# A change to a kernel

A Trainium2 kernel in raw Bass. Each change is traced through the code before it is run; then its result is given, and at the end why.

## The inputs

From the reference program:

~~~python
kernel_name = 'mk_adaln_d1_jaxref_r4_555c22'
~~~

The reference program's inputs, by name, type and shape:

~~~text
L0_attn_x: float32 [4, 512, 512]
L0_attn_Wq: float32 [512, 2048]
L0_attn_bq: float32 [2048]
L0_attn_Wk: float32 [512, 2048]
L0_attn_bk: float32 [2048]
L0_attn_Wv: float32 [512, 2048]
L0_attn_bv: float32 [2048]
L0_attn_Wo: float32 [2048, 512]
L0_attn_bo: float32 [512]
L0_ffn_gate_weight: float32 [8, 512]
L0_ffn_w_gate: float32 [8, 352, 512]
L0_ffn_w_up: float32 [8, 352, 512]
L0_ffn_w_down: float32 [8, 512, 352]
L0_ffn_sw_gate: float32 [704, 512]
L0_ffn_sw_up: float32 [704, 512]
L0_ffn_sw_down: float32 [512, 704]
L0_c: float32 [4, 512]
L0_wmod: float32 [512, 3072]
~~~

## The kernel

This version passes the check below. Parts that the changes do not touch are left out, as marked.

~~~python
from contextlib import ExitStack
import numpy as np
import concourse.bass as bass
from concourse import mybir
F32 = mybir.dt.float32
F32R = mybir.dt.float32r
I32 = mybir.dt.int32
U32 = mybir.dt.uint32
ALU = mybir.AluOpType
ACT = mybir.ActivationFunctionType
AX_X = mybir.AxisListType.X
P = 128
D = 512
DC = D // P
B = 4
T = 512
TT = T // P
NT = B * TT
N = B * T
H = 16
# ... lines 21 to 36 left out
SCALE = float(1.0 / np.sqrt(np.float32(P)))
# ... lines 38 to 63 left out
    }
    flat = np.concatenate([np.asarray(rows[name], np.float32) for name, _ in COEFS])
    return np.ascontiguousarray(np.broadcast_to(flat, (P, COEF_W)))
def adaln_layer(nc, x, wq, bq, wk, bk, wv, bv, wo, bo, gate_t, wexp, c_t, wmod, ident_in, causal_in,
                tri_in, coef_in, out):
    ctx = ExitStack()
    with ctx:
        def sem(name):
            return ctx.enter_context(nc.semaphore(name))
        def sbuf(scope, name, shape, dt=F32):
# ... lines 74 to 80 stand in the diff
        rows_d = dram("ffn_rows", (N + NSLOT * P, D))
        y_d = dram("slot_results", (NSLOT * P, D))
        bank = [ctx.enter_context(nc.psum_tensor(f"bank{i}", [P, T], F32)) for i in range(8)]
        ident = sbuf(ctx, "ident", [P, P])
        causal = sbuf(ctx, "causal", [P, P])
        bq_c = sbuf(ctx, "bq_c", [P, H])
        bk_c = sbuf(ctx, "bk_c", [P, H])
        bv_c = sbuf(ctx, "bv_c", [P, H])
        modc = sbuf(ctx, "modc", [P, 2, DC, B])
        zero = sbuf(ctx, "zero", [P, D])
        bo_b = sbuf(ctx, "bo_b", [P, D])
        acc = sbuf(ctx, "acc", [P, NT, D])
# ... lines 93 to 100 left out
        acc_cols = acc[:, :, :].rearrange("p t d -> p (t d)")
        stage = [acc_cols[:, s * DC * D:(s + 1) * DC * D].rearrange("p (c n) -> p c n", c=DC) for s in range(3)]
# ... lines 103 to 107 left out
        wv_raw = sbuf(s12, "wv_raw", [P, DC, 2 * P])
# ... lines 109 to 117 left out
        c_silu = sbuf(s1, "c_silu", [P, DC, B])
        mod_row = sbuf(s1, "mod_row", [B, 2, D])
# ... lines 120 to 123 left out
        wv_hi = sbuf(s2, "wv_hi", [P, DC, 2 * P], F32R)
        wv_lo = sbuf(s2, "wv_lo", [P, DC, 2 * P], F32R)
# ... lines 126 to 193 left out
        rows_1 = sbuf(s3, "rows_1", [P, NT, D])
        s3.close()
        def cf(name, width, *dims):
            a = coef[:, COEF_AT[name]:COEF_AT[name] + width]
            return a.rearrange(*dims[0:1], **dims[1]) if dims else a
        const_ld = sem("const_ld")
        c_ld = sem("c_ld")
        stage_ld = [sem(f"stage_ld{s}") for s in range(3)]
        x_ld = sem("x_ld")
        silu_c = sem("silu_c")
# ... lines 204 to 211 stand in the diff
        mh_ok = sem("minus_half_ok")
        split_hi = sem("split_hi")
        ln_chain = sem("ln_chain")
        ln_var = sem("ln_var")
        ln_seed = sem("ln_seed")
        xn_ok = sem("xn_ok")
        tx_full = sem("tx_full")
        hf_ok = sem("h_full_ok")
        hhi_ok = sem("h_hi_ok")
        hlo_ok = sem("h_lo_ok")
# ... lines 222 to 227 left out
        wv_ld = sem("wv_ld")
        wo_ld = sem("wo_ld")
        wk_ok = sem("wk_ok")
        wv_ok = sem("wv_ok")
        wo_ok = sem("wo_ok")
        acc_ok = sem("acc_ok")
        q_ld = sem("q_ld")
        q_ok = sem("q_split")
        k_full = sem("k_full")
        k_hi_ok = sem("k_hi_ok")
        k_ok = sem("k_ok")
# ... lines 239 to 260 left out
        bo_ld = sem("bo_ld")
        mods_ld = [sem(f"mods_ld{b}") for b in range(B)]
# ... lines 263 to 310 left out
        def wait_apart(eng, *waits):
            waits = [(s, v if isinstance(v, int) else eng.to_reg(v)) for s, v in waits]
            eng.wait_ge(c_ld, 16)
            for s, v in waits:
                eng.wait_ge(s, v)
        def walk_steps(eng, step):
            step(0, 0, True, False)
            with eng.Fori(0, HP - 1) as p:
# ... lines 319 to 329 left out
        out_t = out.rearrange("(t p) d -> p t d", p=P)
        rows_t = rows_d.rearrange("(t p) d -> p t d", p=P)
        y_t = y_d.rearrange("(t p) d -> p t d", p=P)
        q_v = q_d.rearrange("b j p t -> p b j t")
        loads = [("mod", 0), ("mod", 1)] + [("wq", g) for g in range(4)] + [("mod", m) for m in range(2, 6)]
        load_at = {what: i for i, what in enumerate(loads)}
        def stage1_over(eng):
            eng.wait_ge(q_full, B * H)
            eng.wait_ge(hlo_ok, NT)
# ... lines 339 to 345 stand in the diff
            sp.dma_start(x_in, x_t[:, 0:TT, :]).then_inc(x_ld, 16)
            for i, (kind, m) in enumerate(loads[:-1]):
                if i == 2:
                    sp.dma_start(ident[:, :], ident_in).then_inc(const_ld, 16)
                    sp.dma_start(causal[:, :], causal_in).then_inc(const_ld, 16)
                    sp.dma_start(bq_c[:, :], bq).then_inc(const_ld, 16)
                    sp.dma_start(bk_c[:, :], bk).then_inc(const_ld, 16)
                    sp.dma_start(bv_c[:, :], bv).then_inc(const_ld, 16)
                if i >= 3:
                    was, k = loads[i - 3]
                    if was == "mod":
                        sp.wait_ge(mod_full, k + 1)
                    else:
# ... lines 359 to 368 stand in the diff
            sp.dma_start(wo_raw[:, :, :], wo_v[:, 0:2, :]).then_inc(wo_ld, 16)
            def q_rows(b, more):
                if more:
                    sp.wait_ge(tx_full, b * TT + TT)
                    sp.dma_start(x_in, x_t[:, bass.ds((b + 1) * TT, TT), :]).then_inc(x_ld, 16)
                for j in range(H):
                    sp.wait_ge(q_ev, b * H + (j + 1))
                    sp.dma_start(q_v[:, bass.ds(b, 1), j, :], q_out[:, j % 4, :].unsqueeze(1))\
                      .then_inc(q_st[j % 4], 16)
                    if not more and j == H // 2:
# ... lines 379 to 385 stand in the diff
            i = len(loads) - 1
            sp.dma_start(stage[i % 3], wmod_v[:, :, 5 * D:6 * D]).then_inc(stage_ld[i % 3], 16)
            for m in range(2, 5):
                store_mod(m)
            q_rows(B - 1, False)
            stage1_over(sp)
            def load_q(p, b):
                sp.dma_start(q_raw[:, :, :], q_v[:, b, :, bass.ds(p * 64, 64)]).then_inc(q_ld, 16)
            load_q(0, 0)
            for s in range(2):
                sp.dma_start(ch_raw[:, s, :], wexp[:, s * CH:(s + 1) * CH]).then_inc(ch_ld[s], 16)
            slots = rows_d[N:, :].rearrange("(a p) d -> p a d", p=P)
            sp.wait_ge(zero_ok, 1)
# ... lines 399 to 405 stand in the diff
                sp.dma_start(xr[:, :, :], x_t[:, b * TT:(b + 1) * TT, :]).then_inc(xr_ld, 16)
            def store_h2(b):
                sp.wait_ge(h2_ok, b * TT + TT)
                sp.dma_start(rows_t[:, b * TT:(b + 1) * TT, :], h2[:, :, :]).then_inc(h2_st, 16)
            def step(p, b, first, last):
                n = p * B + b
                tail = b - 1 if isinstance(p, int) and p == HP - 1 else -1
                if tail == 2:
                    sp.wait_ge(wk_ok, HP)
# ... lines 415 to 417 left out
                if not last:
                    sp.wait_ge(q_ok, n * 2 + 2)
                    load_q(p if b < B - 1 else p + 1, (b + 1) % B)
                if b == 2:
                    sp.dma_start(slots[:, bass.ds(p * (NSLOT // HP), NSLOT // HP), :],
                                 zero[:, :].unsqueeze(1).to_broadcast([P, NSLOT // HP, D])).then_inc(zero_st, 16)
                if b == 1 and not (isinstance(p, int) and p == HP - 1):
# ... lines 425 to 427 left out
                    sp.wait_ge(wv_ok, p + 1)
                    sp.dma_start(wv_raw[:, :, :], wv_v[:, :, bass.ds(nxt, 2 * P)]).then_inc(wv_ld, 16)
# ... lines 430 to 432 left out
                    c, s = n * 4 + q, q % 2
                    sp.wait_ge(ch_ok, c + 1)
                    sp.dma_start(wx_hi_d[:, bass.ds(c * CH, CH)], ch_hi[:, s, :].bitcast(F32)).then_inc(ch_st[s], 16)
                    sp.dma_start(wx_lo_d[:, bass.ds(c * CH, CH)], ch_lo[:, s, :].bitcast(F32)).then_inc(ch_st[s], 16)
                    if not (last and q >= 2):
                        sp.dma_start(ch_raw[:, s, :], wexp[:, bass.ds((c + 2) * CH, CH)]).then_inc(ch_ld[s], 16)
                    if tail >= 0 and q == 1:
                        load_mods(tail)
                        load_xr(tail)
# ... lines 442 to 448 stand in the diff
                sp.wait_ge(ch_st[s], 16 * NCH)
            def load_w(e, s):
                sp.dma_start(w_hi[:, s * WE:(s + 1) * WE].bitcast(F32), wx_hi_d[:, e * WE:(e + 1) * WE]).then_inc(w_ld[s], 16)
                sp.dma_start(w_lo[:, s * WE:(s + 1) * WE].bitcast(F32), wx_lo_d[:, e * WE:(e + 1) * WE]).then_inc(w_ld[s], 16)
            for k, (at, end) in enumerate(((WG, WU), (WU, WD), (WD, WE))):
                sp.dma_start(w_hi[:, at:end].bitcast(F32), wx_hi_d[:, E * WE + at:E * WE + end]).then_inc(we_ld[k], 16)
                sp.dma_start(w_lo[:, at:end].bitcast(F32), wx_lo_d[:, E * WE + at:E * WE + end]).then_inc(we_ld[k], 16)
            load_xr(3)
            load_mods(3)
# ... lines 458 to 484 left out
            def store_y(r, s):
                sp.wait_ge(y_ev, r + 1)
                sp.dma_start(y_t[:, bass.ds(r, 1), :], y_sb[:, s, :].unsqueeze(1)).then_inc(y_st[s], 16)
# ... lines 488 to 500 left out
        def _(pool):
# ... lines 502 to 510 left out
            q_nat_hi = q_hi[:, :, :].rearrange("p h (r j) -> p h r j", j=H)
            q_nat_lo = q_lo[:, :, :].rearrange("p h (r j) -> p h r j", j=H)
            q_in = q_raw[:, :, :].rearrange("p j (h r) -> p h r j", h=2)
# ... lines 514 to 516 left out
                    pool.tensor_copy(hi, raw).then_inc(split_hi, 1)
                    pool.wait_ge(split_hi, base + (k + 1))
                    pool.tensor_tensor(lo, raw, hi.bitcast(F32), ALU.subtract).then_inc(done, 1)
            SPB = [7, 6, 7, 7]
            SPP = sum(SPB)
            def base_of(p, b):
                done = 4 + sum(SPB[:b])
                if isinstance(p, int) and p == HP - 1 and b == B - 1:
                    done -= 1
                return p * SPP + done
# ... lines 527 to 535 stand in the diff
                pool.wait_ge(mods_ld[b], 16)
                pool.tensor_tensor(a, a, mods[:, b, 0:1, :].to_broadcast([P, TT, D]), ALU.mult).then_inc(x1_scaled, 1)
                pool.wait_ge(x1_scaled, b + 1)
                pool.wait_ge(xr_ld, b * 16 + 16)
                pool.tensor_tensor(a, a, xr[:, :, :], ALU.add).then_inc(x1_ok, 1)
            def c_seed_of(b):
                pool.wait_ge(c_var, b + 1)
                pool.tensor_tensor(rs0[:, :], ve[:, :], mh[:, :], ALU.pow).then_inc(c_seed, 1)
            def step(p, b, first, last):
                n = p * B + b
# ... lines 546 to 549 left out
                for h in range(2):
                    if not last:
                        run([(q_in[:, h], q_nat_hi[:, h], q_nat_lo[:, h],
                                    [(q_ld, n * 16 + 32), (s_full, n * 6 + (3 * h + 3))], q_ok)], base + k)
# ... lines 554 to 575 left out
                if b == 3 and not at_end:
                    run([(wv_raw[:, :, :], wv_hi[:, :, :], wv_lo[:, :, :],
                                [(wv_ld, p * 16 + 32), (v_full, n * 2 + 2)], wv_ok)], base + k)
# ... lines 579 to 583 left out
            def add_y(t, n, s):
                wait_apart(pool, (y_gb, n + 1))
                pool.tensor_tensor(acc[:, bass.ds(t, 1), :], acc[:, bass.ds(t, 1), :], y_sb[:, s, :].unsqueeze(1),
                                   ALU.add).then_inc(y_add, 1)
# ... lines 588 to 641 left out
        def _(act):
            act.wait_ge(c_ld, 16)
            act.activation(c_silu[:, :, :], c_in[:, :, :], ACT.Silu).then_inc(silu_c, 1)
            for g in range(4):
                i = load_at["wq", g]
                act.wait_ge(stage_ld[i % 3], 16 * (i // 3 + 1))
                act.activation(wq_hi[:, :, g * D:(g + 1) * D], stage[i % 3], ACT.Copy).then_inc(wq_hi_ok, 1)
                if g == 0:
                    for i in range(TT):
                        act.wait_ge(hf_ok, i + 1)
                        act.activation(h_hi[:, 0:DC, i * P:(i + 1) * P], h_full[:, i % 2], ACT.Copy)\
                           .then_inc(hhi_ok, 1)
            act.wait_ge(const_ld, 5 * 16)
            def q_rows(b, more, first):
                for j in range(H):
# ... lines 657 to 661 left out
                    if more and j >= 11 and j < 15:
                        i = j - 11
                        wait_apart(act, (hf_ok, b * TT + (TT + i + 1)))
                        act.activation(h_hi[:, bass.ds((b + 1) * DC, DC), i * P:(i + 1) * P], h_full[:, i % 2],
                                       ACT.Copy).then_inc(hhi_ok, 1)
            q_rows(0, True, True)
            with act.Fori(1, B - 1) as b:
                q_rows(b, True, False)
            q_rows(B - 1, False, False)
            stage1_over(act)
            def k_part(p, n, h):
                wait_apart(act, (k_full, n * 2 + (h + 1)))
                act.activation(k_hi[:, h, :], bank[h][:, :], ACT.Identity,
# ... lines 675 to 683 stand in the diff
                    h, rows = i // 3, S_PARTS[i % 3]
                    if i % 3 == 0 and not first:
                        act.wait_ge(pt_full, n * 6 + (3 * h - 3))
                    act.wait_ge(s_neg, n * 6 + (i + 1))
                    for r in rows:
                        at = ROW_AT[r] - ROW_AT[rows[0]]
                        ins = act.activation(prob[:, h, ROW_AT[r]:ROW_AT[r] + (r + 1) * P],
                                             bank[2 + i % 2][:, at:at + (r + 1) * P], ACT.Exp,
                                             bias=neg_max[:, h, r:r + 1], scale=SCALE,
                                             accum_out=row_sum[:, h, r:r + 1])
                    ins.then_inc(s_exp, 1)
                def v_part(g):
                    if g == 0 and not first:
                        act.wait_ge(o_full, n * 2)
                    act.wait_ge(v_full, n * 2 + (g + 1))
                    act.activation(v_hi[:, 2 * g:2 * g + 2, :], bank[g][:, :].rearrange("p (i n) -> p i n", i=2),
                                   ACT.Copy).then_inc(v_hi_ok, 1)
                def pt_part(h, g):
                    if g == 0 and not (first and h == 0):
                        act.wait_ge(o_full, n * 2 + h)
                    act.wait_ge(pt_full, n * 6 + (3 * h + g + 1))
                    act.activation(pt_hi[:, PT_AT[g]:PT_AT[g] + PT_LEN[g]], bank[4 + g % 2][:, 0:PT_LEN[g]],
                                   ACT.Copy).then_inc(pt_hi_ok, 1)
                def o_part(h):
                    free = [(wo_full, n * TT)] if h == 0 and not first else []
                    wait_apart(act, *free, (o_full, n * 2 + (h + 1)))
# ... lines 710 to 720 stand in the diff
                    k_part(pn, n + 1, 0)
                pt_part(0, 2)
                o_part(0)
                for g in range(3):
                    pt_part(1, g)
# ... lines 726 to 731 stand in the diff
                act.wait_ge(xt_full, n + 1)
                act.activation(xt_hi[:, s], bank[2][:, :].rearrange("p (c n) -> p c n", c=DC), ACT.Copy)\
                   .then_inc(xt_hi_ok, 1)
            def load_xin(m, s, tile):
                act.dma_start(xin[:, s, :].unsqueeze(1), rows_t[:, bass.ds(tile, 1), :]).then_inc(xin_ld[s], 16)
            def load_hidden(m, s, batch=None):
                if batch is not None:
                    wait_apart(act, (h2_st, batch * 16 + 16))
                load_xin(m, s, m)
            def job(n, s, prev, nxt, load="again", batch=None):
# ... lines 742 to 751 left out
                elif load == "again":
# ... lines 753 to 755 left out
            def ht_part(m):
                act.wait_ge(ht_full, m + 1)
                for f in range(FC):
                    ins = act.activation(ht_hi[0:FK[f], f, :], bank[3][0:FK[f], f * P:(f + 1) * P], ACT.Copy)
                ins.then_inc(ht_hi_ok, 1)
            def y_part(m, s):
# ... lines 762 to 764 left out
                act.activation(y_sb[:, s, :], bank[4 + s][:, :], ACT.Copy).then_inc(y_ev, 1)
# ... lines 766 to 802 left out
            for t in range(NT):
                act.wait_ge(g_ld[t], 32)
                act.activation(rows_0[:, t, :], rows_0[:, t, :], ACT.Copy, scale=top_w[:, 0, t:t + 1])\
                   .then_inc(f_w1, 1)
        @block.tensor
        def _(pe):
# ... lines 809 to 816 left out
            def mod_piece(m):
                i = load_at["mod", m]
                pe.wait_ge(stage_ld[i % 3], 16 * (i // 3 + 1))
                if m >= 1:
                    pe.wait_ge(mod_ev, m)
                for c in range(DC):
                    ins = pe.matmul(bank[6][0:B, :], c_silu[:, c, :], stage[i % 3][:, c, :],
                                    start=(c == 0), stop=(c == DC - 1))
                ins.then_inc(mod_full, 1)
            def transposes(b, i):
                pe.wait_ge(xn_ok, b * TT + (i + 1))
                if not (isinstance(b, int) and b == 0 and i < 2):
                    pe.wait_ge(hf_ok, b * TT + (i - 1))
                for c in range(DC):
# ... lines 831 to 847 stand in the diff
                def hidden(h, c):
                    return h[:, bass.ds(b * DC + c, 1), :].rearrange("p a t -> p (a t)")
                pe.wait_ge(hlo_ok, b * TT + TT)
                for j in range(H):
                    if first and j % 4 == 0:
                        pe.wait_ge(wq_ok, j // 4 + 1)
                    if not (first and j < 4):
                        pe.wait_ge(q_ev, b * H + (j - 3))
                    mm3(bank[j % 4][:, :],
# ... lines 857 to 860 left out
                    if not more and j == H // 2 - 1:
                        mod_piece(5)
# ... lines 863 to 865 left out
            for m in range(2, 5):
                mod_piece(m)
            q_rows(B - 1, False, False)
            pe.wait_ge(q_ev, B * H)
            pe.wait_ge(mod_ev, 6)
# ... lines 871 to 893 left out
            def step(p, b, first, last):
                n = p * B + b
                def scores(i):
                    h, rows = i // 3, S_PARTS[i % 3]
                    if i % 3 == 0:
                        pe.wait_ge(k_ok, n * 2 + (h + 1))
                        pe.wait_ge(q_ok, n * 2 + (h + 1))
# ... lines 901 to 903 left out
                        w = (r + 1) * P
                        at = ROW_AT[r] - ROW_AT[rows[0]]
                        dst = bank[2 + i % 2][:, at:at + w]
                        for k, (a, m) in enumerate(((q_hi, k_hi), (q_hi, k_lo), (q_lo, k_hi))):
                            ins = pe.matmul(dst, a[:, h, r * P:w], m[:, h, 0:w], start=(k == 0), stop=(k == 2))
                    ins.then_inc(s_full, 1)
                def values(t):
                    g, i = t // 2, t % 2
                    if i == 0:
# ... lines 913 to 918 stand in the diff
                               for c in range(DC)])
                    if i == 1:
                        ins.then_inc(v_full, 1)
                def turn(h, groups):
                    if groups[0] == 0:
                        pe.wait_ge(p_ok, n * 6 + (3 * h + 3))
                    for g in groups:
                        blocks = PT_GROUPS[g]
                        if not (first and h == 0 and g < 2):
                            pe.wait_ge(pt_ok, n * 6 + (3 * h + (1 if g == 2 else 0)))
                        for k, at in blocks:
                            for r in range(k, TT):
                                ins = pe.transpose(
                                    bank[4 + g % 2][:, at + (r - k) * P:at + (r - k + 1) * P],
                                    prob[:, h, ROW_AT[r] + k * P:ROW_AT[r] + (k + 1) * P], ident[:, :])
# ... lines 934 to 943 left out
                            vals = slice(h * P, (h + 1) * P)
                            for q, (a, m) in enumerate(((v_hi, pt_hi), (v_hi, pt_lo), (v_lo, pt_hi))):
                                ins = pe.matmul(bank[6 + h][:, k * P:T], a[:, k, vals], m[:, cols],
                                                start=(k == 0 and q == 0), stop=(g == 2 and q == 2))
                    ins.then_inc(o_full, 1)
                def project(i):
                    if not first:
                        free = [(k_ok, n * 2 + 1), (k_ok, n * 2 + 2), (wo_add, n * TT - 3), (wo_add, n * TT - 2)][i]
                        out_tile(n - 1, p if b > 0 else p - 1, i, free)
# ... lines 953 to 958 stand in the diff
                project(1)
                scores(2)
# ... lines 961 to 972 stand in the diff
                next_keys(1, (0,))
                weigh(0)
                turn(1, (0, 1))
                next_keys(1, range(1, DC - 1))
                turn(1, (2,))
                weigh(1)
                next_keys(1, (DC - 1,))
            walk_steps(pe, step)
            out_tile(NIT - 1, HP - 1, 0, (v_ok, 2 * NIT - 1))
# ... lines 982 to 987 left out
            def turn_rows(n, s, count):
# ... lines 989 to 991 left out
                for c in range(DC):
                    ins = pe.transpose(bank[2][:, c * P:(c + 1) * P], xin[:, s, c * P:(c + 1) * P], ident[:, :])
# ... lines 994 to 1014 left out
            def turn_mid(m, s):
# ... lines 1016 to 1018 left out
                for f in range(FC):
                    ins = pe.transpose(bank[3][0:FK[f], f * P:(f + 1) * P],
                                       h_mid[:, s, f * P:f * P + FK[f]], ident[:, :])
# ... lines 1022 to 1072 left out
            def routed(j, first, last):
                for k in range(2):
# ... lines 1075 to 1081 left out
                    else:
# ... lines 1083 to 1085 left out
                        elif k == 0 and isinstance(j, int) and j == 1:
# ... lines 1087 to 1094 left out
                routed(j, False, False)
            routed(NSLOT // 2 - 1, False, True)
            turn_mid(NJ - 1, 1)
            down(NJ - 1, 1, read(0, NSLOT - 1, 1) * WE, (y_ev, NSLOT - 2))
        @block.vector
        def _(dve):
            dc = [0]
            def link(ins):
                dc[0] += 1
                ins.then_inc(dchain, 1)
# ... lines 1105 to 1117 stand in the diff
                    link(dve.tensor_tensor(mod_a[:, :], mod_a[:, :], src, ALU.max))
                    link(dve.tensor_scalar(mod_a[:, :], mod_a[:, :], 0.25, None, ALU.max))
                    link(dve.tensor_scalar(mod_s[:, :], src, 0.0, 2.0, ALU.is_ge, ALU.mult))
                    dve.scalar_tensor_tensor(out=dst, in0=mod_s[:, :], scalar=-1.0, in1=mod_a[:, :],
                                             op0=ALU.add, op1=ALU.mult).then_inc(mod_ev, 1)
            def norm_stats(b, base):
                wait_apart(dve, (x_ld, b * 16 + 16))
                k = [0]
                def chain(ins):
                    k[0] += 1
# ... lines 1128 to 1135 left out
                dve.tensor_scalar(ve[:, :], mv[:, :, 1], EPS, None, ALU.add).then_inc(ln_var, 1)
# ... lines 1137 to 1139 left out
                chain(dve.tensor_scalar(nt1[:, :], nt2[:, :], -0.5, 1.5, ALU.mult, ALU.add))
# ... lines 1141 to 1145 left out
            def modulate(b, i, first):
# ... lines 1147 to 1149 left out
                for c in range(DC):
                    ins = dve.tensor_scalar(h_full[:, i % 2, c, :], bank[4 + i % 2][:, c * P:(c + 1) * P],
                                            modc[:, 1, c, bass.ds(b, 1)], modc[:, 0, c, bass.ds(b, 1)],
                                            ALU.mult, ALU.add)
                ins.then_inc(hf_ok, 1)
            def h_low(b, i):
                dve.wait_ge(hhi_ok, b * TT + (i + 1))
                to = (slice(None), bass.ds(b * DC, DC), slice(i * P, (i + 1) * P))
                dve.tensor_tensor(h_lo[to], h_full[:, i % 2], h_hi[to].bitcast(F32), ALU.subtract)\
                    .then_inc(hlo_ok, 1)
            def wq_low(g):
                i = load_at["wq", g]
                dve.wait_ge(wq_hi_ok, g + 1)
# ... lines 1163 to 1176 stand in the diff
                    h_low(0, i - 1)
            h_low(0, TT - 1)
            for g in range(1, 4):
                wq_low(g)
            def batch(b, first=False):
                norm_stats(b, b * LN_CHAIN)
                for i in range(TT):
                    modulate(b, i, False)
                    if i:
                        h_low(b, i - 1)
# ... lines 1187 to 1189 left out
            for m in range(2, 6):
                mod_piece(m)
            stage1_over(dve)
            def low(dst, src, hi, bias, done):
                if bias is None:
                    dve.tensor_tensor(dst, src, hi.bitcast(F32), ALU.subtract).then_inc(done, 1)
                else:
                    dve.scalar_tensor_tensor(out=dst, in0=src, scalar=bias, in1=hi.bitcast(F32),
                                             op0=ALU.add, op1=ALU.subtract).then_inc(done, 1)
            def k_part(p, n, h):
                dve.wait_ge(k_hi_ok, n * 2 + (h + 1))
                low(k_lo[:, h, :], bank[h][:, :], k_hi[:, h, :], bk_c[:, bass.ds(p * 2 + h, 1)], k_ok)
            k_part(0, 0, 0)
            k_part(0, 0, 1)
            def step(p, b, first, last):
                n = p * B + b
                def maxima(i):
                    h, rows = i // 3, S_PARTS[i % 3]
                    dve.wait_ge(s_full, n * 6 + (i + 1))
                    if len(rows) == 2:
                        diag = bank[2 + i % 2][:, 0:3 * P].rearrange("p (k n) -> p k n", k=3)[:, 0:3:2, :]
                        mask = causal[:, :].unsqueeze(1).to_broadcast([P, 2, P])
# ... lines 1212 to 1214 left out
                    dve.tensor_tensor(diag, diag, mask, ALU.add).then_inc(s_mask, 1)
# ... lines 1216 to 1235 left out
                def v_part(g):
                    dve.wait_ge(v_hi_ok, n * 2 + (g + 1))
                    low(v_lo[:, 2 * g:2 * g + 2, :], bank[g][:, :].rearrange("p (i n) -> p i n", i=2),
                        v_hi[:, 2 * g:2 * g + 2, :], None, v_ok)
                def pt_part(h, g):
                    dve.wait_ge(pt_hi_ok, n * 6 + (3 * h + g + 1))
                    cols = slice(PT_AT[g], PT_AT[g] + PT_LEN[g])
                    low(pt_lo[:, cols], bank[4 + g % 2][:, 0:PT_LEN[g]], pt_hi[:, cols], None, pt_ok)
                def o_part(h):
                    dve.wait_ge(o_hi_ok, n * 2 + (h + 1))
                    low(o_lo[:, h, :], bank[6 + h][:, :], o_hi[:, h, :], bv_c[:, bass.ds(p * 2 + h, 1)], o_ok)
                def add(i):
                    if not first:
                        add_out(n - 1, (b - 1) % B, i)
                def norm2(i):
# ... lines 1251 to 1256 stand in the diff
                add(1)
                maxima(2)
                normalise(0)
                add(2)
                maxima(3)
                normalise(1)
                add(3)
# ... lines 1264 to 1273 stand in the diff
                normalise(5)
                norm2(1)
                if not last:
                    k_part(pn, n + 1, 0)
                pt_part(0, 2)
                norm2(2)
                o_part(0)
                for g in range(3):
                    pt_part(1, g)
                norm2(3)
                o_part(1)
# ... lines 1285 to 1291 stand in the diff
                dve.tensor_tensor(acc[:, t, :], acc[:, t, :], bank[i % 2][:, :], ALU.add).then_inc(wo_add, 1)
            def c_piece(b, i):
                tiles = range(TT)
                if i == 0:
                    dve.wait_ge(x1_ok, b + 1)
                    for t in tiles:
                        ins = dve.bn_stats(stat[:, t, :], acc[:, b * TT + t, :])
                    ins.then_inc(c_chain, 1)
                elif i == 1:
                    dve.wait_ge(c_chain, b * C_CHAIN + 1)
# ... lines 1302 to 1305 left out
                    dve.tensor_scalar(ve[:, :], mv[:, :, 1], EPS, None, ALU.add).then_inc(c_var, 1)
                elif i == 2:
# ... lines 1308 to 1312 left out
                    dve.tensor_scalar(nt1[:, :], nt2[:, :], -0.5, 1.5, ALU.mult, ALU.add).then_inc(c_chain, 1)
# ... lines 1314 to 1318 left out
                if i >= 2:
                    for t in (2 * i - 4, 2 * i - 3):
                        dve.scalar_tensor_tensor(
                            out=h2[:, t, :], in0=acc[:, b * TT + t, :], scalar=mv[:, t, 0:1],
                            in1=mods[:, b, 2, :], op0=ALU.subtract, op1=ALU.mult).then_inc(c_xn, 1)
                    for t in (2 * i - 4, 2 * i - 3):
                        dve.wait_ge(c_xn, b * TT + t + 1)
                        dve.scalar_tensor_tensor(
                            out=h2[:, t, :], in0=h2[:, t, :], scalar=rstd[:, t:t + 1],
                            in1=mods[:, b, 1, :], op0=ALU.mult, op1=ALU.add).then_inc(h2_ok, 1)
# ... lines 1329 to 1349 left out
            def y_part(m, s, b):
# ... lines 1351 to 1353 left out
                dve.tensor_tensor(y_sb[:, s, :].unsqueeze(1), bank[4 + s][:, :].unsqueeze(1),
                                  gb_row(b), ALU.mult).then_inc(y_gb, 1)
            def job(n, s, prev, nxt, b_prev=None, route=False, between=None):
# ... lines 1357 to 1367 left out
                if route:
                    dve.wait_ge(lg_full, n + 1)
                    dve.tensor_copy(lg[:, bass.ds(n, 1), :], bank[6][:, 0:E].unsqueeze(1)).then_inc(lg_ok, 1)
# ... lines 1371 to 1384 left out
            def bt(a):
                return a.unsqueeze(2).to_broadcast([P, NT, E])
# ... lines 1387 to 1398 left out
            def softmax():
                dve.wait_ge(rt_exp, 1)
                link(dve.tensor_reduce(r1[:, 0, :], sc[:, :, :], AX_X, ALU.add))
# ... lines 1402 to 1406 left out
            def others():
                link(dve.scalar_tensor_tensor(out=rb[:, :, :], in0=oh1[:, :, :], scalar=-4.0,
                                              in1=sc[:, :, :], op0=ALU.mult, op1=ALU.add))
                link(dve.tensor_reduce(r1[:, 4, :], rb[:, :, :], AX_X, ALU.max))
            def second_expert():
# ... lines 1412 to 1414 left out
                dve.tensor_tensor(hot[:, :, :], oh1[:, :, :], oh2[:, :, :], ALU.add).then_inc(rt_hot, 1)
            def weights():
                link(dve.tensor_tensor(r1[:, 5, :], r1[:, 3, :], r1[:, 4, :], ALU.add))
                link(dve.tensor_scalar(r1[:, 5, :], r1[:, 5, :], 1e-20, None, ALU.add))
# ... lines 1419 to 1423 left out
            def totals():
# ... lines 1425 to 1427 left out
                link(dve.tensor_tensor_scan(cum_et[:, :, :].rearrange(flat), cf("keep", NT * E),
                                            cnt_et[:, :, :].rearrange(flat), 0.0, ALU.mult, ALU.add))
            def tiles_of():
                total = cum_et[:, :, NT - 1:NT]
                link(dve.tensor_tensor(over[:, :, :], total.to_broadcast([P, E, NT]),
                                       cf("edges", NT * E, "p (e t) -> p e t", dict(t=NT)), ALU.is_gt))
                link(dve.tensor_reduce(e1[:, 0, :], over[:, :, :], AX_X, ALU.add))
                link(dve.tensor_scalar(e1[:, 1, :], e1[:, 0, :], 1.0, None, ALU.max))
            def first_tiles():
                link(dve.tensor_tensor_scan(e1[:, 2, :], cf("one_e", E), e1[:, 1, :], 0.0, ALU.mult, ALU.add))
                link(dve.tensor_tensor(e1[:, 3, :], e1[:, 2, :], e1[:, 1, :], ALU.subtract))
                link(dve.tensor_tensor(cum_et[:, :, :], cum_et[:, :, :], cnt_et[:, :, :], ALU.subtract))
            def slots_of():
                link(dve.scalar_tensor_tensor(
                    out=over[:, :, :], in0=e1[:, 3, :].unsqueeze(2).to_broadcast([P, E, NT]), scalar=float(P),
                    in1=cum_et[:, :, :], op0=ALU.mult, op1=ALU.add))
                link(dve.tensor_tensor(slot_base[:, :, :], before, over[:, :, :].rearrange("p e t -> p t e"),
                                       ALU.add))
            def position(c):
                link(dve.tensor_tensor(ra[:, :, :], slot_base[:, :, :], (oh1, oh2)[c][:, :, :], ALU.mult))
                link(dve.tensor_reduce(r1[:, 7, :], ra[:, :, :], AX_X, ALU.add))
                link(dve.tensor_copy(pos_i[:, c, :], r1[:, 7, :]))
                dve.tensor_scalar(pos_r[:, c, :], r1[:, 7, :], float(N), None, ALU.add).then_inc(pos_ok, 1)
                dve.wait_ge(pos_ok, c + 1)
            def begun():
                tiles = cf("tiles", NSLOT * E, "p (j e) -> p j e", dict(e=E))
                first_ = e1[:, 3, :].unsqueeze(1).to_broadcast([P, NSLOT, E])
                link(dve.tensor_tensor(j_le[:, :, :], first_, tiles, ALU.is_le))
                link(dve.tensor_tensor(j_eq[:, :, :], first_, tiles, ALU.is_equal))
            def table(row):
                src, name = ((j_le, "parity"), (j_le, "even"), (j_le, "odd"),
                             (j_le, "next"), (j_eq, "load_0"), (j_eq, "load_1"))[row]
                weight = cf(name, E).unsqueeze(1).to_broadcast([P, NSLOT, E])
                link(dve.tensor_tensor(j_t[:, :, :], src[:, :, :], weight, ALU.mult))
                link(dve.tensor_reduce(j_f[:, row, :], j_t[:, :, :], AX_X, ALU.add))
# ... lines 1463 to 1492 left out
            for t in range(NT):
                a = rows_1[:, t, :]
                dve.wait_ge(f_w1, t + 1)
                dve.scalar_tensor_tensor(out=a, in0=a, scalar=top_w[:, 1, t:t + 1],
                                         in1=rows_0[:, t, :], op0=ALU.mult, op1=ALU.add).then_inc(f_w2, 1)
# ... lines 1498 to 1500 left out
                dve.tensor_tensor(a, a, acc[:, t, :], ALU.add).then_inc(f_ok, 1)
# ... lines 1502 to 1542 left out
~~~

## The check

Each version is built for the chip and then run in the instruction-level simulator with its race detector on. The run must end, and the outputs must be finite and agree with the reference within bounds. A version can fail by a data race, a semaphore race, a deadlock, NaN or inf, wrong values, a read of memory that it has not written, or a refusal by the build. The simulator fills memory that was never written with NaN and refuses most reads of bytes that still belong to an earlier tile.

## Change 1, to the kernel above

~~~diff
--- before.py
+++ after.py
@@ -74,7 +74,7 @@
             return scope.enter_context(nc.sbuf_tensor(name, shape, dt))
         def dram(name, shape, dt=F32):
             return nc.dram_tensor(name, shape, dt, kind="Internal").ap()
-        mod_d = dram("mod_rows", (B, 6 * D))
+        mod_d = dram("mod_rows", (B, 4 * D))
         q_d = dram("q_transposed", (B, H, P, T))
         wx_hi_d = dram("experts_hi", (P, NX * WE))
         wx_lo_d = dram("experts_lo", (P, NX * WE))
@@ -204,8 +204,6 @@
         mod_full = sem("mod_full")
         mod_ev = sem("mod_ev")
         mod_st = [sem("mod_st0"), sem("mod_st1")]
-        modt_full = sem("modt_full")
-        modc_ok = sem("modc_ok")
         wq_hi_ok = sem("wq_hi_ok")
         wq_ok = sem("wq_ok")
         dchain = sem("dve_chain")
@@ -339,7 +337,7 @@
             for s in q_st:
                 eng.wait_ge(s, 16 * B * H // 4)
             for s in mod_st:
-                eng.wait_ge(s, 3 * 16)
+                eng.wait_ge(s, 2 * 16)
         @block.sync
         def _(sp):
             sp.dma_start(c_in[:, :, :], c_t.rearrange("(c p) b -> p c b", p=P)).then_inc(c_ld, 16)
@@ -359,10 +357,6 @@
                         sp.wait_ge(wq_ok, k + 1)
                 src = (wmod_v if kind == "mod" else wq_v)[:, :, m * D:(m + 1) * D]
                 sp.dma_start(stage[i % 3], src).then_inc(stage_ld[i % 3], 16)
-                if i == 5:
-                    for r in range(2):
-                        sp.wait_ge(mod_ev, r + 1)
-                        sp.dma_start(mod_d[:, r * D:(r + 1) * D], mod_row[:, r, :]).then_inc(mod_st[r], 16)
             sp.dma_start(bo_b[:, :], bo.to_broadcast([P, D])).then_inc(bo_ld, 16)
             sp.dma_start(wk_raw[:, :, :], wk_v[:, :, 0:2 * P]).then_inc(wk_ld, 16)
             sp.dma_start(wv_raw[:, :, :], wv_v[:, :, 0:2 * P]).then_inc(wv_ld, 16)
@@ -379,7 +373,7 @@
                         store_mod(5)
             def store_mod(m):
                 sp.wait_ge(mod_ev, m + 1)
-                sp.dma_start(mod_d[:, m * D:(m + 1) * D], mod_row[:, m % 2, :]).then_inc(mod_st[m % 2], 16)
+                sp.dma_start(mod_d[:, (m - 2) * D:(m - 1) * D], mod_row[:, m % 2, :]).then_inc(mod_st[m % 2], 16)
             with sp.Fori(0, B - 1) as b:
                 q_rows(b, True)
             sp.wait_ge(mod_full, 3)
@@ -399,7 +393,7 @@
             def load_mods(b):
                 sp.wait_ge(v_full, (NIT - B + b) * 2 + 2)
                 sp.dma_start(mods[:, b, :, :].rearrange("p k d -> p (k d)"),
-                             mod_d[b:b + 1, 2 * D:6 * D].to_broadcast([P, 4 * D])).then_inc(mods_ld[b], 16)
+                             mod_d[b:b + 1, :].to_broadcast([P, 4 * D])).then_inc(mods_ld[b], 16)
             def load_xr(b):
                 if b:
                     sp.wait_ge(x1_ok, b)
@@ -442,7 +436,7 @@
                 if tail >= 1:
                     store_h2(tail - 1)
             for s in range(2):
-                sp.wait_ge(mod_st[s], 3 * 16)
+                sp.wait_ge(mod_st[s], 2 * 16)
             walk_steps(sp, step)
             sp.wait_ge(wo_add, NIT * TT)
             for s in range(2):
@@ -527,9 +521,9 @@
             run([(wk_raw[:, :, :], wk_hi[:, :, :], wk_lo[:, :, :], [(wk_ld, 16)], wk_ok)], 0)
             stage1_over(pool)
             run([
+                (wv_raw[:, :, :], wv_hi[:, :, :], wv_lo[:, :, :], [(wv_ld, 16)], wv_ok),
                 (q_in[:, 0], q_nat_hi[:, 0], q_nat_lo[:, 0], [(q_ld, 16)], q_ok),
-                (q_in[:, 1], q_nat_hi[:, 1], q_nat_lo[:, 1], [], q_ok),
-                (wv_raw[:, :, :], wv_hi[:, :, :], wv_lo[:, :, :], [(wv_ld, 16)], wv_ok)], 1)
+                (q_in[:, 1], q_nat_hi[:, 1], q_nat_lo[:, 1], [], q_ok)], 1)
             def c_pre(b):
                 a = acc[:, b * TT:(b + 1) * TT, :]
                 pool.wait_ge(wo_add, (NIT - B + b) * TT + TT)
@@ -675,9 +669,6 @@
                                bias=bk_c[:, bass.ds(p * 2 + h, 1)]).then_inc(k_hi_ok, 1)
             k_part(0, 0, 0)
             k_part(0, 0, 1)
-            act.wait_ge(bo_ld, 16)
-            act.activation(acc[:, :, :], bo_b[:, :].unsqueeze(1).to_broadcast([P, NT, D]), ACT.Copy)\
-               .then_inc(acc_ok, 1)
             def step(p, b, first, last):
                 n = p * B + b
                 def exps(i):
@@ -710,11 +701,19 @@
                     act.activation(o_hi[:, h, :], bank[6 + h][:, :], ACT.Identity,
                                    bias=bv_c[:, bass.ds(p * 2 + h, 1)]).then_inc(o_hi_ok, 1)
                 pn = p if b < B - 1 else p + 1
+                if first:
+                    v_part(0)
+                    act.wait_ge(bo_ld, 16)
+                    act.activation(acc[:, 0:NT // 2, :], bo_b[:, :].unsqueeze(1).to_broadcast([P, NT // 2, D]),
+                                   ACT.Copy).then_inc(acc_ok, 1)
+                    v_part(1)
                 for i in range(5):
                     exps(i)
-                v_part(0)
+                if not first:
+                    v_part(0)
                 exps(5)
-                v_part(1)
+                if not first:
+                    v_part(1)
                 pt_part(0, 0)
                 pt_part(0, 1)
                 if not last:
@@ -726,6 +725,9 @@
                 o_part(1)
                 if not last:
                     k_part(pn, n + 1, 1)
+                if first:
+                    act.activation(acc[:, NT // 2:, :], bo_b[:, :].unsqueeze(1).to_broadcast([P, NT // 2, D]),
+                                   ACT.Copy).then_inc(acc_ok, 1)
             walk_steps(act, step)
             act.wait_ge(wo_add, NIT * TT)
             def xt_part(n, s):
@@ -831,17 +833,20 @@
                     ins = pe.transpose(bank[4 + i % 2][:, c * P:(c + 1) * P], x_in[:, i, c * P:(c + 1) * P],
                                        ident[:, :])
                 ins.then_inc(tx_full, 1)
-            mod_piece(0)
+            def mod_columns(m):
+                i = load_at["mod", m]
+                pe.wait_ge(stage_ld[i % 3], 16 * (i // 3 + 1))
+                for j in range(DC):
+                    for c in range(DC):
+                        ins = pe.matmul(bank[7 - m][:, j * B:(j + 1) * B],
+                                        stage[i % 3][:, c, j * P:(j + 1) * P], c_silu[:, c, :],
+                                        start=(c == 0), stop=(c == DC - 1))
+                ins.then_inc(mod_full, 1)
+            mod_columns(0)
             pe.wait_ge(const_ld, 5 * 16)
             transposes(0, 0)
             transposes(0, 1)
-            mod_piece(1)
-            for m in range(2):
-                pe.wait_ge(mod_ev, m + 1)
-                for c in range(DC):
-                    ins = pe.transpose(bank[7][:, (m * DC + c) * B:(m * DC + c + 1) * B],
-                                       mod_row[:, m, c * P:(c + 1) * P], ident[0:B, 0:B])
-            ins.then_inc(modt_full, 1)
+            mod_columns(1)
             for i in range(2, TT):
                 transposes(0, i)
             def q_rows(b, more, first):
@@ -913,6 +918,8 @@
                         pe.wait_ge(wv_ok, p + 1)
                         if not first:
                             pe.wait_ge(wo_add, n * TT + (g - 1))
+                        else:
+                            pe.wait_ge(k_ok, g + 1)
                     rows = slice(t * P, (t + 1) * P)
                     ins = mm3(bank[g][:, i * 2 * P:(i + 1) * 2 * P],
                               [(h_hi[:, b * DC + c, rows], h_lo[:, b * DC + c, rows], wv_hi[:, c, :], wv_lo[:, c, :])
@@ -953,6 +960,9 @@
                 def next_keys(h, chunks):
                     if not last:
                         keys(n + 1, p if b < B - 1 else p + 1, (b + 1) % B, h, chunks)
+                if first:
+                    for t in range(TT):
+                        values(t)
                 scores(0)
                 scores(1)
                 project(0)
@@ -961,12 +971,15 @@
                 project(2)
                 scores(3)
                 project(3)
-                values(0)
+                if not first:
+                    values(0)
                 scores(4)
-                values(1)
+                if not first:
+                    values(1)
                 scores(5)
-                values(2)
-                values(3)
+                if not first:
+                    values(2)
+                    values(3)
                 turn(0, (0, 1))
                 next_keys(0, range(DC))
                 turn(0, (2,))
@@ -1105,13 +1118,13 @@
                 dve.wait_ge(dchain, dc[0])
             def mod_piece(m):
                 dst = mod_row[:, m % 2, :]
-                if m >= 2:
-                    dve.wait_ge(mod_st[m % 2], 16 * (m // 2))
+                if m >= 4:
+                    dve.wait_ge(mod_st[m % 2], 16)
                 dve.wait_ge(mod_full, m + 1)
                 src = bank[6][0:B, :]
-                if m in (1, 4):
+                if m == 4:
                     dve.tensor_scalar(dst, src, 1.0, None, ALU.add).then_inc(mod_ev, 1)
-                elif m in (0, 3):
+                elif m == 3:
                     dve.tensor_copy(dst, src).then_inc(mod_ev, 1)
                 else:
                     link(dve.tensor_scalar(mod_a[:, :], src, -1.0, None, ALU.mult))
@@ -1163,14 +1176,12 @@
                 dve.tensor_tensor(wq_lo[:, :, g * D:(g + 1) * D], stage[i % 3],
                                   wq_hi[:, :, g * D:(g + 1) * D].bitcast(F32), ALU.subtract).then_inc(wq_ok, 1)
             norm_stats(0, 0)
-            mod_piece(0)
-            dve.wait_ge(const_ld, 5 * 16)
-            mod_piece(1)
+            for m in range(2):
+                dve.wait_ge(mod_full, m + 1)
+                columns = bank[7 - m][:, 0:DC * B].rearrange("p (c b) -> p c b", c=DC)
+                dve.tensor_scalar(modc[:, m], columns, float(m), None, ALU.add).then_inc(mod_ev, 1)
             wq_low(0)
-            dve.wait_ge(modt_full, 1)
-            dve.tensor_copy(modc[:, :, :, :].rearrange("p m c b -> p (m c b)"), bank[7][:, 0:2 * DC * B])\
-                .then_inc(modc_ok, 1)
-            dve.wait_ge(modc_ok, 1)
+            dve.wait_ge(mod_ev, 2)
             for i in range(TT):
                 modulate(0, i, True)
                 if i:
@@ -1251,6 +1262,9 @@
                     if isinstance(p, int) and p == HP - 1 and b >= 2:
                         c_piece(b - 2, i)
                 pn = p if b < B - 1 else p + 1
+                if first:
+                    v_part(0)
+                    v_part(1)
                 maxima(0)
                 maxima(1)
                 add(0)
@@ -1264,10 +1278,12 @@
                 normalise(2)
                 maxima(4)
                 normalise(3)
-                v_part(0)
+                if not first:
+                    v_part(0)
                 maxima(5)
                 normalise(4)
-                v_part(1)
+                if not first:
+                    v_part(1)
                 norm2(0)
                 pt_part(0, 0)
                 pt_part(0, 1)
@@ -1285,7 +1301,7 @@
                 if not last:
                     k_part(pn, n + 1, 1)
                 if first:
-                    dve.wait_ge(acc_ok, 1)
+                    dve.wait_ge(acc_ok, 2)
             def add_out(m, b, i):
                 dve.wait_ge(wo_full, m * TT + (i + 1))
                 t = b * TT + i
~~~

### Trace

1. The diff, hunk by hunk.
- `mod_d` shrinks from (B, 6·D) to (B, 4·D).
- Semaphores `modt_full` and `modc_ok` are removed.
- `stage1_over`: `mod_st` threshold 48 becomes 32.
- SP: the stores of pieces 0 and 1 at `i == 5` go, with their `mod_ev` waits.
- `store_mod`: column offset (m−2)·D.
- `load_mods`: reads the whole row.
- SP before `walk_steps`: `mod_st` 48 becomes 32.
- Pool: the wv split precedes the q splits.
- ACT: the `acc` seed is removed before `step`; with `first`, `v_part(0)`, half seed, `v_part(1)` come first; the second half seed ends the step.
- PE: `mod_columns(m)` writes `bank[7 - m]`; the `mod_row` transposes and their `mod_ev` waits go.
- PE `values`: new `k_ok` wait when `first`; the four calls move ahead of `scores`.
- DVE `mod_piece`: `mod_st` wait only for m ≥ 4.
- DVE: `modc[:, m]` filled from `bank[7 - m]`; `const_ld` wait goes; `mod_ev` ≥ 2 wait.
- DVE: `v_part` first; `acc_ok` ≥ 2.

2. Is `mod_columns` the right value and legal? lhsT is `stage[:, c, j*P:(j+1)*P]` [128,128], rhs `c_silu[:, c, :]` [128,4], so out is [128,4] at columns j·4: out[p,b] = mod[b, j·128+p]. The view `"p (c b) -> p c b"` matches `modc` [P,2,DC,B]. `float(m)` adds 0 for piece 0 and 1 for piece 1, as the old copy and add did. The four j groups in one bank run in sequence, each finished before the next `start`. The Trainium skill, "PSUM — Partial Sum Buffer", states that such a start clears bits and leaves data. The values hold. The `silu_c` wait is not in the diff; lines 809 to 816 are left out.

3. Do stage slots stay guarded? Loads 0 and 1 use slots 0 and 1. Load 3 waits `mod_full` ≥ 1, load 4 waits `mod_full` ≥ 2. `mod_columns` raises `mod_full` once each on its last matmul, and matmuls complete in order. Closed by `ins.then_inc(mod_full, 1)`.

4. Banks 6 and 7 in stage 1. DVE reads bank 7 after `mod_full` ≥ 1 and bank 6 after ≥ 2. PE writes bank 6 for m=1 while DVE may read bank 7: different banks. The next write of bank 6 is `mod_piece(2)`, behind `pe.wait_ge(mod_ev, m)` = 2, which needs both DVE reads. Later bank 7 writes follow `pe.wait_ge(mod_ev, 6)`. `modulate` reads `modc` after `dve.wait_ge(mod_ev, 2)`. No conflict here.

5. `mod_st` counts. m=2 and 4 raise `mod_st0`, m=3 and 5 raise `mod_st1`: 32 each, matching both new thresholds. m=2 and 3 are the first writes of `mod_row[:, 0]` and `[:, 1]` and need no wait. m=4 waits 16 on `mod_st0`; can 16 come from another DMA? The only other increment is `store_mod(4)`, behind `mod_ev` ≥ 5, which that piece raises. m=5 is the same with 6. Offsets 0, 512, 1024, 1536 fill all 2048 columns that `load_mods` reads. The counts agree.

6. Removed waits. SP lost `mod_ev` ≥ 1, 2 ahead of the `bo_b`, `wk_raw`, `wv_raw`, `wo_raw` loads. `bo_b` and `wv_raw` are allocated before the `s1` tiles, so they share no bytes with `c_silu` or `mod_row`. SP has also passed `wq_ok` ≥ 1 at i=5, raised by `wq_low(0)` after both DVE pieces. DVE lost `const_ld` ≥ 80 before its reads of `bq_c`, `bk_c`, `causal`. PE passes `const_ld` before `transposes(0, 0)`, and `modulate` reads those banks, its waits standing in lines 1147 to 1149, left out. `k_part` waits `k_hi_ok`, raised by ACT after its own `const_ld` wait, which carries the order for the later constants.

7. Pool reorder. `run` counts `split_hi` as `base + (k + 1)`: 2, 3, 4 in either order, and `base_of` starts at 4. `q_ok` still reaches 1 for head 0 and 2 for head 1. `wv_ld` ≥ 16 was issued early, so no new cycle. The q wait `(q_ld, 16)` still precedes both q splits.

8. First step, banks 0 and 1. Keys for n=0 sit in `bank[h]`; ACT `k_part` reads, then DVE `k_part` reads and raises `k_ok`. `values(0)`, g=0, waits `k_ok` ≥ 1; `values(2)`, g=1, waits ≥ 2. Both readers are done before the overwrite. ACT `v_part(g)` waits `v_full` ≥ g+1, DVE waits `v_hi_ok` ≥ g+1, so the two never read one bank together. Is there a cycle? `values` needs `wv_ok` ≥ 1, `k_ok`, none of which depends on scores; `scores(0)` follows. `exps` and `maxima` follow their `v_part` calls, which need only `values`. No deadlock.

9. Next writers of banks 0 and 1. `next_keys(h)` writes `bank[h]`; its waits stand in lines 871 to 893, left out. `turn(0, ...)` waits `p_ok` ≥ 3, raised through `normalise`, which now comes after both DVE `v_part` calls, so the reads are earlier than before. `v_ok` and `v_full` totals are unchanged at 2 per step.

10. `v_hi` and `v_lo` written earlier. ACT and DVE both pass `stage1_over` first, so aliased stage 1 bytes are released.

11. The `acc` seed against `stage`. `stage[s]` is `acc` columns s·2048 to (s+1)·2048, tiles 0 to 11. Readers: PE `mod_piece(5)` (load 9, slot 0), DVE `wq_low`, ACT. Both halves follow `stage1_over(act)`, as the old seed did; `q_full` ≥ 64 comes from PE after `mod_piece(5)` at j=7, and the k matmuls follow `mod_ev` ≥ 6. The first half covers tiles 0 to 7, the second 8 to 15, with NT // 2 = 8: disjoint writes, no same-engine overlap. The second reads `bo_b` after the `bo_ld` wait earlier in the same step.

12. First read of `acc`. `add_out` runs from n=1, tiles 0 to 3, after `dve.wait_ge(acc_ok, 2)`. Can that wait hang? ACT's second seed follows `k_part(pn, 1, 1)`, waiting `k_full` ≥ 4; DVE has already waited `k_hi_ok` ≥ 4 just before. `step(0, 0, True, False)` is outside `Fori`, so `acc_ok` rises exactly twice. Both increments are needed, so no ambiguity.

13. `k_ok` ≥ 1 and ≥ 2 on PE: increments 3 and 4 need keys of n=1, which PE issues later, so only the intended increments meet these waits.

14. Weighing. No traced step reaches a fault. The riskiest new access is `values` overwriting the keys in banks 0 and 1, closed by `pe.wait_ge(k_ok, g + 1)`; next is bank 6, closed by `pe.wait_ge(mod_ev, m)`. The remaining risk lies in left-out waits. The forecast is a pass.

Verdict before the run: it passes the check (chance of passing: 82 in 100).

### Result

The version passed the check.

## Why change 1 passed

A near version failed with a data race:

~~~text
PsumBankConflict: PSUM bank conflict (core 0): DVE READ(bank7) and the earlier PE WRITE(bank7) both use PSUM bank 7, partitions 0-31, and nothing orders them: the earlier instruction is PE instruction #29 and engine DVE is only synchronized with PE instructions through #16.
Prior Instruction I-3351 :  PE Matmult out=[dt.float32@bank7_set+20:[[512, 128], [1, 4]]] in=[dt.float32@c_silu_set:[[16, 128], [1, 4]], dt.float32@acc_set+2176:[[8192, 128], [1, 128]]] start_tensor_calc=True stop_tensor_calc=False tile_size=(128, 128) tile_position=(0, 0) 
[cut]
~~~

From that version to this one (the hunks that bear on the fault; 10 others are left out):

~~~diff
--- before.py
+++ after.py
@@ -831,5 +839,5 @@
                 for j in range(DC):
                     for c in range(DC):
-                        ins = pe.matmul(bank[7][:, (m * DC + j) * B:(m * DC + j + 1) * B],
+                        ins = pe.matmul(bank[7 - m][:, j * B:(j + 1) * B],
                                         stage[i % 3][:, c, j * P:(j + 1) * P], c_silu[:, c, :],
                                         start=(c == 0), stop=(c == DC - 1))
@@ -1161,8 +1177,8 @@
                                   wq_hi[:, :, g * D:(g + 1) * D].bitcast(F32), ALU.subtract).then_inc(wq_ok, 1)
             norm_stats(0, 0)
-            columns = bank[7][:, 0:2 * DC * B].rearrange("p (m c b) -> p m c b", m=2, c=DC)
             for m in range(2):
                 dve.wait_ge(mod_full, m + 1)
-                dve.tensor_scalar(modc[:, m], columns[:, m], float(m), None, ALU.add).then_inc(mod_ev, 1)
+                columns = bank[7 - m][:, 0:DC * B].rearrange("p (c b) -> p c b", c=DC)
+                dve.tensor_scalar(modc[:, m], columns, float(m), None, ALU.add).then_inc(mod_ev, 1)
             wq_low(0)
             dve.wait_ge(mod_ev, 2)
~~~

The weak place is the pair of column results from `mod_columns`. DVE reads piece 0 after only `mod_full` ≥ 1, and PE starts `mod_columns(1)` with no `mod_ev` wait, so the two can overlap in time. The index `bank[7 - m]`, on the PE matmul and on the DVE `columns` view, makes that safe: DVE reads bank 7 while PE writes bank 6.

The near version packed both pieces into `bank[7]`. Its message names a write at `bank7_set+20` from `acc_set+2176`. Column 20 is (1·4+1)·4 and 2176 is 2048+128, so this is m=1, j=1, c=0. The count agrees: 16 matmuls, 8 transposes, then the fifth matmul gives #29. DVE was synchronized through #16, the last matmul of piece 0, so the read is likely the m=0 `tensor_scalar` on columns 0 to 15.

The columns are disjoint, but the Trainium skill, "PSUM — Partial Sum Buffer", states that two engines on one bank and quadrant collide whatever the columns; the message applies the same rule. The original kernel read these columns of bank 7 once, after `modt_full`, when all writes were done. Reuse of bank 6 by `mod_piece(2)` is held by `pe.wait_ge(mod_ev, m)` at 2. A chip run of either version: not run.

The trace in hindsight. One detail of step 6 does not match the printed code: it lists `bq_c` among the constants that DVE reads, but the printed DVE lines read `bk_c`, `bv_c` and `causal`, and none reads `bq_c`. The slip did not bear on the verdict, since `bv_c` is also read after the `k_hi_ok` wait. Step 4 decided it: "PE writes bank 6 for m=1 while DVE may read bank 7: different banks" is the overlap on which the near version failed. Step 14 ranked that place below the `values` overwrite and cited only the later `mod_ev` wait, not the bank split. Left-out lines carried steps 2 (`silu_c` wait), 6 (`modulate` waits, placement of `wk_raw` and `wo_raw`), 7 (head of `run`), 9 (`keys` waits, source of `p_ok`) and 11 (source of `q_full`). The pass settles those doubts for the simulator's detector only.

To carry over. When a change lets one engine evacuate part of a PSUM result while the PE still writes the next part, check that the parts sit in different banks or quadrants, or that a wait orders them; disjoint columns of one bank do not suffice.
